# Start-up of the pipelined three-layer kernel reworked: block 1 staged in SBUF, most early layer-1 groups in whole fp32, split weight fold, later weight splitting, and warm-up matmuls

A Trainium2 kernel in raw Bass, reviewed for correctness before it was run.

## The reference

~~~python
import numpy as np
import jax
import jax.numpy as jnp
def _softmax(x, axis=-1):
    return jax.nn.softmax(x, axis=axis)
def _gelu(x):
    return jax.nn.gelu(x, approximate=True)
def _silu(x):
    return jax.nn.silu(x)
def _sigmoid(x):
    return jax.nn.sigmoid(x)
def _layernorm(x, axis=-1, eps=1e-05):
    m = jnp.mean(x, axis=axis, keepdims=True)
    v = jnp.var(x, axis=axis, keepdims=True)
    return (x - m) / jnp.sqrt(v + eps)
def _scatter_add(tgt, idx, src, axis=0):
    return tgt.at[idx].add(src)
def _segment_sum(src, seg, n):
    return jax.ops.segment_sum(src, seg, n)
kernel_name = 'mk_rec_standalone_d1_rec_r8_55eb64'
def setup_inputs(seed: int=0):
    np.random.seed(seed)
    _w = jnp.asarray
    def _rec_inputs():
        import jax
        import jax.numpy as jnp
        _rk = jax.random.key(seed)
        r_x = -0.000849101 + 1.0004 * jax.random.normal(jax.random.fold_in(_rk, 1), (512, 39, 16), jnp.float32)
        return r_x
    r_x = _rec_inputs()
    def _L0_rec_setup():
        import jax, jax.numpy as jnp
        import numpy as np
        LAYER_SIZES = [128, 128, 128]
        F0 = 39
        D = 16
        B = 256
        key = jax.random.key(seed)
        ks = jax.random.split(key, 4)
        field_nums = [F0, LAYER_SIZES[0] // 2, LAYER_SIZES[1] // 2]
        x = jax.random.normal(ks[0], (B, F0, D), dtype=jnp.float32)
        W0 = jax.random.normal(ks[1], (F0 * field_nums[0], LAYER_SIZES[0]), dtype=jnp.float32) * 0.05
        W1 = jax.random.normal(ks[2], (F0 * field_nums[1], LAYER_SIZES[1]), dtype=jnp.float32) * 0.05
        W2 = jax.random.normal(ks[3], (F0 * field_nums[2], LAYER_SIZES[2]), dtype=jnp.float32) * 0.05
        b0 = jnp.zeros((LAYER_SIZES[0],), jnp.float32)
        b1 = jnp.zeros((LAYER_SIZES[1],), jnp.float32)
        b2 = jnp.zeros((LAYER_SIZES[2],), jnp.float32)
        return {'x': x, 'W0': W0, 'W1': W1, 'W2': W2, 'b0': b0, 'b1': b1, 'b2': b2}
    _L0_rec_all = _L0_rec_setup()
    _L0_rec_in = {k: v for k, v in _L0_rec_all.items() if k in ('W0', 'W1', 'W2', 'b0', 'b1', 'b2')}
    del _L0_rec_all
    return {'r_x': r_x, 'L0_rec_W0': _L0_rec_in['W0'], 'L0_rec_W1': _L0_rec_in['W1'], 'L0_rec_W2': _L0_rec_in['W2'], 'L0_rec_b0': _L0_rec_in['b0'], 'L0_rec_b1': _L0_rec_in['b1'], 'L0_rec_b2': _L0_rec_in['b2']}
def reference(r_x, L0_rec_W0, L0_rec_W1, L0_rec_W2, L0_rec_b0, L0_rec_b1, L0_rec_b2):
    import jax
    import jax.numpy as jnp
    def _L0_rec_ref(x, W0, W1, W2, b0, b1, b2):
        import jax, jax.numpy as jnp
        import numpy as np
        LAYER_SIZES = [128, 128, 128]
        F0 = 39
        D = 16
        B = 256
        Ws = [W0, W1, W2]
        bs = [b0, b1, b2]
        h = x
        outs = []
        n_layers = len(LAYER_SIZES)
        for i, S in enumerate(LAYER_SIZES):
            Fk = h.shape[1]
            Wr = Ws[i].reshape(F0, Fk, S)
            out = jax.nn.relu(jnp.einsum('bfd,bgd,fgs->bsd', x, h, Wr) + bs[i][None, :, None])
            if i != n_layers - 1:
                h, direct = (out[:, :S // 2], out[:, S // 2:])
            else:
                direct = out
            outs.append(direct)
        result = jnp.concatenate(outs, axis=1)
        return jnp.sum(result, axis=-1)
    y = _L0_rec_ref(r_x, L0_rec_W0, L0_rec_W1, L0_rec_W2, L0_rec_b0, L0_rec_b1, L0_rec_b2)
    return y
_drawn_inputs = setup_inputs
def setup_inputs(seed=0):
    import zlib
    import numpy as np
    out = dict(_drawn_inputs(seed))
    spreads = {'L0_rec_b0': (0.0, 0.308), 'L0_rec_b1': (0.0, 0.481), 'L0_rec_b2': (0.0, 0.486)}
    factors = {}
    for name, (base, spread) in spreads.items():
        noise = np.random.default_rng([zlib.crc32(name.encode()), seed]).standard_normal(out[name].shape)
        drawn = base * np.exp(spread * noise) if base else spread * noise
        out[name] = jnp.asarray(drawn.astype(out[name].dtype))
    for name, factor in factors.items():
        out[name] = (out[name] * factor).astype(out[name].dtype)
    return out
~~~

## The kernel before

This version passed the check below.

~~~python
from contextlib import ExitStack
import concourse.bass as bass
from concourse import mybir
F32 = mybir.dt.float32
F32R = mybir.dt.float32r
ALU = mybir.AluOpType
ACT = mybir.ActivationFunctionType
AX_X = mybir.AxisListType.X
FIELDS = 39
DIM = 16
BATCH = 512
SIZE = 128
HALF = SIZE // 2
COLS = BATCH * DIM
N = 512
BLOCKS = COLS // N
PAIRS = BLOCKS // 2
BB = N // DIM
SHIFTS = FIELDS // 2 + 1
PER = 3
T0 = -(-SHIFTS // PER)
P0 = PER * FIELDS
P0_LAST = (SHIFTS - PER * (T0 - 1)) * FIELDS
T12 = -(-FIELDS // 2)
G = 2
TILES = (T0, T12, T12)
KINDS = ("WPWP", "PWPWPPVPPV", "PPWPVPPWPV")
G12 = len(KINDS[1])
SCHEDULE = "111112100122221001212222"
FIRST_0 = (1, 3, 0, 2)
SCHEDULE_0 = "111100001111112222222222"
SCHEDULE_1 = "111222222211000011111222"
RELU1_AT_1 = 3
WHOLE_RING, RAW_RING, HI_RING, LO_RING = 4, 4, 6, 4
V_LAG = 2
XREP_AT = 5
RELU0_AT = 21
RELU1_AT = 0
RELU2_AT = 3
SUM1_AT = 7
SUM2_AT = 8
assert KINDS[1][-1] == KINDS[2][-1] == "V"
def steps(schedule):
    seen, full = [0, 0, 0], []
    for c in schedule:
        layer = int(c)
        full.append((layer, seen[layer], KINDS[layer][seen[layer]]))
        seen[layer] += 1
    assert seen == [len(k) for k in KINDS]
    return full
STEP = steps(SCHEDULE)
BEGIN = {-1: [(0, g, "W") for g in range(len(KINDS[0]))],
         0: [(1, g, KINDS[1][g]) for g in FIRST_0] + steps(SCHEDULE_0)[len(FIRST_0):],
         1: steps(SCHEDULE_1)}
def order(j):
    if isinstance(j, int):
        return [e for e in BEGIN.get(j, STEP) if 0 <= j + (1, 0, -1)[e[0]] < BLOCKS]
    return STEP
def before(kinds, j, pos):
    here = sum(e[2] in kinds for e in order(j)[:pos])
    if isinstance(j, int):
        return here + sum(e[2] in kinds for i in range(-1, j) for e in order(i))
    return before(kinds, 1, 0) + (j - 1) * sum(e[2] in kinds for e in STEP) + here
def first_of(j, layer):
    return next(g for l, g, _ in order(j) if l == layer)
def tiles_of(layer, g):
    return range(G * g, min(G * g + G, TILES[layer]))
def rows_of(layer, t):
    if layer == 0:
        return P0 if t < T0 - 1 else P0_LAST
    return 128
def weight_places():
    place, n = {}, {"split": 0, "whole": 0}
    for layer, g, kind in sorted(STEP):
        for t in tiles_of(layer, g):
            if kind != "W":
                place[layer, t] = n["split"]
                n["split"] += 1
            elif layer:
                place[layer, t] = n["whole"]
                n["whole"] += 1
            else:
                place[layer, t] = t
    return place, n["split"], n["whole"]
PLACE, N_SPLIT, N_WHOLE = weight_places()
SPLIT_TILES = [[t for l, g, k in sorted(STEP) if l == layer and k != "W" for t in tiles_of(l, g)]
               for layer in range(3)]
SPLIT_FROM = [PLACE[layer, ts[0]] for layer, ts in enumerate(SPLIT_TILES)]
SPLIT_COUNT = [len(ts) for ts in SPLIT_TILES]
SPLIT0 = [(PLACE[0, tiles_of(0, g)[0]], tiles_of(0, g)) for g, k in enumerate(KINDS[0]) if k != "W"]
SPLIT2_BEFORE = (1, 6)
assert len(SPLIT0) > 0 and SPLIT_COUNT[1] <= 16 and SPLIT_COUNT[2] <= 16
def cin(nc, x, x0, w0a, w0b, w1, w2, w_rest, b, out):
    with ExitStack() as ctx:
        def sb(name, shape, dt=F32):
            return ctx.enter_context(nc.sbuf_tensor(name, shape, dt))
        def psum(name, shape):
            return ctx.enter_context(nc.psum_tensor(name, shape, F32))
        def sem(name):
            return ctx.enter_context(nc.semaphore(name))
        w0 = sb("w0", [128, T0, SIZE])
        w_whole = sb("w_whole", [128, N_WHOLE, SIZE])
        w_hi = sb("w_hi", [128, N_SPLIT, SIZE], F32R)
        w_lo = sb("w_lo", [128, N_SPLIT, SIZE], F32R)
        bias = sb("bias", [128, 3])
        xfirst = sb("xfirst", [128, 1 + T0, N])
        xshift = xfirst[0:P0, 1:1 + T0, :]
        xwide = sb("xwide", [128, 2, T12, N])
        z_whole = sb("z_whole", [128, WHOLE_RING, G, N])
        z_raw = sb("z_raw", [128, RAW_RING, G, N])
        z_hi = sb("z_hi", [128, HI_RING, G, N], F32R)
        z_lo = sb("z_lo", [128, LO_RING, G, N], F32R)
        direct = sb("direct", [128, 2, N])
        last = sb("last", [128, N])
        sums01 = sb("sums01", [128, BATCH])
        sums2 = sb("sums2", [128, BATCH])
        acc = [psum(f"acc{l}", [128, N]) for l in range(3)]
        h = [psum("h0", [128, N]), psum("h1", [128, N])]
        xrep_psum = psum("xrep_psum", [128, N])
        z_psum = psum("z_psum", [128, G, N])
        stage = [None, xwide[:, 1, T12 - 4:T12, :].rearrange("p a (b s) -> p (a b) s", s=SIZE),
                 xwide[:, 1, T12 - 8:T12 - 4, :].rearrange("p a (b s) -> p (a b) s", s=SIZE)]
        w0t = direct[:].rearrange("p a (b s) -> p (a b) s", s=SIZE)[:, 0:T0, :]
        w0_in = sem("w0_in")
        w0_folded = sem("w0_folded")
        w_staged = [None, sem("w1_staged"), sem("w2_staged")]
        w_whole_in = sem("w_whole_in")
        w_hi_made = sem("w_hi_made")
        w_lo_made = sem("w_lo_made")
        w1_lo_made = sem("w1_lo_made")
        w2_lo_made = sem("w2_lo_made")
        bias_in = sem("bias_in")
        xfirst_in = sem("xfirst_in")
        xfirst_head_in = [sem("xfirst_head_in0"), sem("xfirst_head_in1")]
        xw_in = [[sem(f"xw_in{p}_{g}") for g in range(G12)] for p in range(2)]
        made = {k: sem(f"z_made_{k}") for k in "WPV"}
        hi_made = sem("hi_made")
        lo_made = {"P": sem("lo_made_P"), "V": sem("lo_made_V")}
        whole_used = sem("whole_used")
        split_used = sem("split_used")
        xrep_ready = sem("xrep_ready")
        h_ready = [sem("h0_ready"), sem("h1_ready")]
        acc_read = [sem(f"acc_read{l}") for l in range(3)]
        summed = sem("summed")
        out_sent = sem("out_sent")
        def step_of(pair, par):
            return 2 * pair + 1 + par
        def slot(kinds, pair, par, pos, ring):
            j = step_of(pair, par)
            return before(kinds, j if isinstance(j, int) else 3 + par, pos) % ring
        for kinds, ring in (("W", WHOLE_RING), ("P", RAW_RING), ("PV", HI_RING), ("PV", LO_RING)):
            assert 2 * sum(e[2] in kinds for e in STEP) % ring == 0
        def place_of(j, layer):
            return [e[:2] for e in order(j)].index((layer, len(KINDS[layer]) - 1))
        def made_all(j, layer):
            at = place_of(j, layer)
            kind = order(j)[at][2]
            return made[kind], before(kind, j, at) + 1
        def ready(eng, semaphore, value):
            if not isinstance(value, int) or value > 0:
                eng.wait_ge(semaphore, value)
        def take(eng, z, hi, lo, layer, g):
            n = len(tiles_of(layer, g))
            rows = P0 if layer == 0 else 128
            if layer and g == G12 - 1:
                under = slice(HALF, 128)
                eng.tensor_tensor(lo[:, 0:n - 1, :], z[:, 0:n - 1, :], hi[:, 0:n - 1, :].bitcast(F32), ALU.subtract)
                return eng.tensor_tensor(hi[under, n - 1, :], z[under, n - 1, :], hi[under, n - 1, :].bitcast(F32),
                                         ALU.subtract)
            return eng.tensor_tensor(lo[0:rows, 0:n, :], z[0:rows, 0:n, :], hi[0:rows, 0:n, :].bitcast(F32),
                                     ALU.subtract)
        block = ctx.enter_context(nc.Block())
        @block.sync
        def _(sp):
            def load_first(j, landed, slots=range(1 + T0)):
                src = bass.AP(x0.tensor, x0.offset + 128 * (1 + T0) * N * j + N * slots[0],
                              [[(1 + T0) * N, 128], [1, len(slots) * N]])
                sp.dma_start(xfirst[:, slots[0]:slots[-1] + 1, :], src).then_inc(landed, 16)
            def load_wide(j, half, g):
                src = bass.AP(x.tensor, x.offset + 128 * T12 * N * j + 128 * G * N * g, [[G * N, 128], [1, G * N]])
                sp.dma_start(xwide[:, half, G * g:G * (g + 1), :], src).then_inc(xw_in[half][g], 16)
            def refill(pair, par):
                j = step_of(pair, par)
                for pos, (layer, g, kind) in enumerate(order(j)):
                    if layer == 0 and g == len(KINDS[0]) - 1 and not (isinstance(j, int) and j + 2 >= BLOCKS):
                        sp.wait_ge(*made_all(j, 0))
                        load_first(j + 2, xfirst_in)
                    if layer == 2 and not (isinstance(j, int) and j + 1 >= BLOCKS):
                        sp.wait_ge(made[kind], before(kind, j, pos) + 1)
                        load_wide(j + 1, par, g)
            load_first(0, xfirst_head_in[0], range(0, 1 + G))
            sp.dma_start(w0[:], w0a).then_inc(w0_in, 16)
            sp.dma_start(w0t, w0b).then_inc(w0_in, 16)
            load_first(0, xfirst_head_in[1], range(1 + G, 1 + 2 * G))
            sp.dma_start(bias[:], b).then_inc(bias_in, 16)
            load_first(0, xfirst_in, range(1 + 2 * G, 1 + T0))
            sp.dma_start(stage[1][:, 0:SPLIT_COUNT[1], :], w1).then_inc(w_staged[1], 16)
            sp.dma_start(w_whole[:], w_rest).then_inc(w_whole_in, 16)
            for g in FIRST_0:
                load_wide(0, 0, g)
            sp.wait_ge(*made_all(-1, 0))
            load_first(1, xfirst_in)
            for g in range(4, 6):
                load_wide(0, 0, g)
            sp.dma_start(stage[2][:, 0:SPLIT_COUNT[2], :], w2).then_inc(w_staged[2], 16)
            for g in range(6, G12):
                load_wide(0, 0, g)
            for g in range(G12 - 4):
                load_wide(1, 1, g)
            sp.wait_ge(*made_all(0, 0))
            load_first(2, xfirst_in)
            sp.wait_ge(w1_lo_made, 1)
            sp.wait_ge(w2_lo_made, 1)
            for g in range(G12 - 4, G12):
                load_wide(1, 1, g)
            for par in range(2):
                refill(0, par)
            with sp.Fori(1, PAIRS - 2) as pair:
                for par in range(2):
                    refill(pair, par)
            for par in range(2):
                refill(PAIRS - 2, par)
            done = BATCH - BB
            sp.wait_ge(summed, 2 * BLOCKS - 1)
            sp.dma_start(out[0:HALF, :], sums01[HALF:SIZE, :]).then_inc(out_sent, 16)
            sp.dma_start(out[HALF:SIZE, :], sums01[0:HALF, :]).then_inc(out_sent, 16)
            sp.dma_start(out[SIZE:2 * SIZE, 0:done], sums2[:, 0:done]).then_inc(out_sent, 16)
            sp.wait_ge(summed, 2 * BLOCKS)
            sp.dma_start(out[SIZE:2 * SIZE, done:BATCH], sums2[:, done:BATCH]).then_inc(out_sent, 16)
            sp.wait_ge(out_sent, 64)
        @block.vector
        def _(dve):
            def products(pair, par, pos):
                j = step_of(pair, par)
                layer, g, kind = order(j)[pos]
                n = len(tiles_of(layer, g))
                rows = P0 if layer == 0 else 128
                if layer == 0:
                    if g == 0:
                        dve.wait_ge(xrep_ready, j + 2)
                    if isinstance(j, int) and j == -1:
                        if g < len(xfirst_head_in):
                            dve.wait_ge(xfirst_head_in[g], 16)
                        elif g == len(xfirst_head_in):
                            dve.wait_ge(xfirst_in, 16)
                    elif g == 0:
                        dve.wait_ge(xfirst_in, 16 * (j + 2))
                    in0 = xrep_psum[0:P0, None, :].to_broadcast([P0, n, N])
                    in1 = xshift[:, G * g:G * g + n, :]
                elif layer == 1:
                    if g == first_of(j, 1):
                        dve.wait_ge(h_ready[0], 2 * (j + 1))
                    dve.wait_ge(xw_in[1 - par][g], 16 * (pair + par + 1))
                    in0 = h[0][:, None, :].to_broadcast([128, n, N])
                    in1 = xwide[:, 1 - par, G * g:G * g + n, :]
                else:
                    if g == 0:
                        dve.wait_ge(h_ready[1], 2 * j)
                    in0 = h[1][:, None, :].to_broadcast([128, n, N])
                    in1 = xwide[:, par, G * g:G * g + n, :]
                number = before(kind, j, pos)
                if kind == "W":
                    ready(dve, whole_used, number - WHOLE_RING + 1)
                    dst = z_whole[0:rows, slot("W", pair, par, pos, WHOLE_RING), 0:n, :]
                elif kind == "P":
                    ready(dve, lo_made["P"], number - RAW_RING + 1)
                    dst = z_raw[0:rows, slot("P", pair, par, pos, RAW_RING), 0:n, :]
                else:
                    ready(dve, lo_made["V"], number)
                    dst = z_psum[0:rows, 0:n, :]
                nc.vector.tensor_tensor(dst, in0, in1, ALU.mult).then_inc(made[kind], 1)
            def subtract(pair, par, pos):
                j = step_of(pair, par)
                layer, g, _ = order(j)[pos]
                number = before("PV", j, pos)
                dve.wait_ge(hi_made, number + 1)
                ready(dve, split_used, number - LO_RING + 1)
                take(nc.vector, z_psum,
                     z_hi[:, slot("PV", pair, par, pos, HI_RING)],
                     z_lo[:, slot("PV", pair, par, pos, LO_RING)], layer, g).then_inc(lo_made["V"], 1)
            def sum_direct(j, half):
                dve.wait_ge(acc_read[1], j + 1)
                nc.vector.tensor_reduce(sums01[:, bass.ds(BB * j, BB)],
                                        direct[:, half, :].rearrange("p (b d) -> p b d", d=DIM),
                                        AX_X, ALU.add).then_inc(summed, 1)
            def sum_last(j):
                dve.wait_ge(acc_read[2], j + 1)
                nc.vector.tensor_reduce(sums2[:, bass.ds(BB * j, BB)],
                                        last[:].rearrange("p (b d) -> p b d", d=DIM),
                                        AX_X, ALU.add).then_inc(summed, 1)
            def step(pair, par):
                j = step_of(pair, par)
                late = []
                if (not isinstance(j, int) or j > 1) and order(j - 1)[-1][2] == "V":
                    late.append((V_LAG - 1, pair + par - 1, 1 - par, len(order(j - 1)) - 1))
                for pos, (layer, g, kind) in enumerate(order(j)):
                    while late and (kind == "V" or pos > late[0][0]):
                        subtract(*late.pop(0)[1:])
                    if pos == SUM1_AT and not (isinstance(j, int) and j < 1):
                        sum_direct(j - 1, par)
                    if pos == SUM2_AT and not (isinstance(j, int) and j < 2):
                        sum_last(j - 2)
                    products(pair, par, pos)
                    if kind == "V":
                        late.append((pos + V_LAG, pair, par, pos))
                kept = order(j)[-1][2] == "V" and not (isinstance(j, int) and j == 0)
                for p in late[:-1] if kept else late:
                    subtract(*p[1:])
            products(-1, 0, 0)
            dve.wait_ge(w0_in, 32)
            nc.vector.tensor_tensor(w0[:], w0[:], w0t, ALU.add).then_inc(w0_folded, 1)
            for pos in range(1, len(order(-1))):
                products(-1, 0, pos)
            step(-1, 1)
            a, n = SPLIT_FROM[2], SPLIT_COUNT[2]
            dve.wait_ge(w_hi_made, len(SPLIT0) + 2)
            nc.vector.tensor_tensor(w_lo[:, a:a + n, :], stage[2][:, 0:n, :], w_hi[:, a:a + n, :].bitcast(F32),
                                    ALU.subtract).then_inc(w2_lo_made, 1)
            for par in range(2):
                step(0, par)
            with dve.Fori(1, PAIRS - 1) as pair:
                for par in range(2):
                    step(pair, par)
            for par in range(2):
                step(PAIRS - 1, par)
            subtract(PAIRS - 1, 1, len(order(BLOCKS)) - 1)
            sum_last(BLOCKS - 1)
        @block.gpsimd
        def _(pool):
            def subtract(pair, par, pos):
                j = step_of(pair, par)
                layer, g, _ = order(j)[pos]
                number = before("PV", j, pos)
                pool.wait_ge(hi_made, number + 1)
                ready(pool, split_used, number - LO_RING + 1)
                take(nc.gpsimd, z_raw[:, slot("P", pair, par, pos, RAW_RING)],
                     z_hi[:, slot("PV", pair, par, pos, HI_RING)],
                     z_lo[:, slot("PV", pair, par, pos, LO_RING)], layer, g).then_inc(lo_made["P"], 1)
            def step(pair, par):
                j = step_of(pair, par)
                for pos, (layer, g, kind) in enumerate(order(j)):
                    if kind == "P":
                        subtract(pair, par, pos)
            def split(raw, a, n, rows, hi_count):
                pool.wait_ge(w_hi_made, hi_count)
                return nc.gpsimd.tensor_tensor(w_lo[0:rows, a:a + n, :], raw, w_hi[0:rows, a:a + n, :].bitcast(F32),
                                               ALU.subtract)
            for i, (a, ts) in enumerate(SPLIT0):
                split(w0[0:P0, ts[0]:ts[-1] + 1, :], a, len(ts), P0, i + 1).then_inc(w_lo_made, 1)
            split(stage[1][:, 0:SPLIT_COUNT[1], :], SPLIT_FROM[1], SPLIT_COUNT[1], 128,
                  len(SPLIT0) + 1).then_inc(w1_lo_made, 1)
            step(-1, 1)
            for par in range(2):
                step(0, par)
            with pool.Fori(1, PAIRS - 1) as pair:
                for par in range(2):
                    step(pair, par)
            for par in range(2):
                step(PAIRS - 1, par)
        @block.tensor
        def _(pe):
            def contract(pair, par, pos):
                j = step_of(pair, par)
                layer, g, kind = order(j)[pos]
                ts = tiles_of(layer, g)
                last_g = g == len(KINDS[layer]) - 1
                first_g = g == first_of(j, layer)
                dst = acc[layer][:, :]
                number = before(kind, j, pos)
                def matmul(w, z, t, first, final):
                    rows = rows_of(layer, t)
                    place = t if w is w0 else PLACE[layer, t]
                    return nc.tensor.matmul(dst, w[0:rows, place, :], z[0:rows, t - G * g, :],
                                            start=first and first_g and t == G * g,
                                            stop=final and t == TILES[layer] - 1)
                if first_g:
                    if layer == 2 and isinstance(j, int) and j == 1:
                        pe.wait_ge(w2_lo_made, 1)
                    ready(pe, acc_read[layer], j + (1, 0, -1)[layer])
                if kind == "W":
                    pe.wait_ge(made["W"], number + 1)
                    z = z_whole[:, slot("W", pair, par, pos, WHOLE_RING)]
                    for t in ts:
                        mm = matmul(w0 if layer == 0 else w_whole, z, t, True, True)
                    mm.then_inc(whole_used, 1)
                    return
                if isinstance(j, int) and j == 0:
                    if layer == 0:
                        pe.wait_ge(w_lo_made, len(SPLIT0))
                    else:
                        pe.wait_ge(w1_lo_made, 1)
                pe.wait_ge(hi_made, before("PV", j, pos) + 1)
                hi = z_hi[:, slot("PV", pair, par, pos, HI_RING)]
                stacked = ts[-1] if layer and last_g else None
                ts = [t for t in ts if t != stacked]
                for t in ts:
                    matmul(w_hi, hi, t, True, False)
                for t in ts:
                    matmul(w_lo, hi, t, False, False)
                pe.wait_ge(lo_made[kind], number + 1)
                lo = z_lo[:, slot("PV", pair, par, pos, LO_RING)]
                for t in ts:
                    mm = matmul(w_hi, lo, t, False, stacked is None)
                if stacked is not None:
                    matmul(w_hi, hi, stacked, False, False)
                    mm = matmul(w_lo, hi, stacked, False, True)
                mm.then_inc(split_used, 1)
            def step(pair, par):
                for pos in range(len(order(step_of(pair, par)))):
                    contract(pair, par, pos)
            pe.wait_ge(w0_folded, 1)
            step(-1, 0)
            pe.wait_ge(w_whole_in, 16)
            step(-1, 1)
            for par in range(2):
                step(0, par)
            with pe.Fori(1, PAIRS - 1) as pair:
                for par in range(2):
                    step(pair, par)
            for par in range(2):
                step(PAIRS - 1, par)
        @block.scalar
        def _(act):
            def high_part(pair, par, pos):
                j = step_of(pair, par)
                layer, g, kind = order(j)[pos]
                n = len(tiles_of(layer, g))
                rows = P0 if layer == 0 else 128
                act.wait_ge(made[kind], before(kind, j, pos) + 1)
                ready(act, split_used, before("PV", j, pos) - HI_RING + 1)
                if kind == "P":
                    src = z_raw[0:rows, slot("P", pair, par, pos, RAW_RING), 0:n, :]
                else:
                    src = z_psum[0:rows, 0:n, :]
                nc.scalar.copy(z_hi[0:rows, slot("PV", pair, par, pos, HI_RING), 0:n, :], src).then_inc(hi_made, 1)
            def relu(dst, src, layer, rows):
                return nc.scalar.activation(dst, src, ACT.Relu, bias=bias[rows, layer:layer + 1])
            def wait_acc(layer, j):
                at = place_of(j, layer)
                if order(j)[at][2] == "W":
                    act.wait_ge(whole_used, before("W", j, at) + 1)
                else:
                    act.wait_ge(split_used, before("PV", j, at) + 1)
            def copy_xrep(j):
                if isinstance(j, int) and j == -1:
                    act.wait_ge(xfirst_head_in[0], 16)
                else:
                    act.wait_ge(xfirst_in, 16 * (j + 2))
                if not isinstance(j, int) or j >= 0:
                    act.wait_ge(*made_all(j - 1, 0))
                nc.scalar.copy(xrep_psum[0:P0, :], xfirst[0:P0, 0, :]).then_inc(xrep_ready, 1)
            def relu0(j, half):
                wait_acc(0, j)
                if not isinstance(j, int) or j >= 0:
                    act.wait_ge(*made_all(j, 1))
                a = acc[0]
                relu(h[0][0:HALF, :], a[0:HALF, :], 0, slice(0, HALF)).then_inc(h_ready[0], 1)
                relu(h[0][HALF:, :], a[0:HALF, :], 0, slice(0, HALF)).then_inc(h_ready[0], 1)
                relu(direct[HALF:, half, :], a[HALF:, :], 0, slice(HALF, SIZE)).then_inc(acc_read[0], 1)
            def relu1(j, half):
                wait_acc(1, j - 1)
                if not isinstance(j, int) or j > 1:
                    act.wait_ge(*made_all(j - 1, 2))
                a = acc[1]
                relu(h[1][0:HALF, :], a[HALF:, :], 1, slice(HALF, SIZE)).then_inc(h_ready[1], 1)
                relu(h[1][HALF:, :], a[HALF:, :], 1, slice(HALF, SIZE)).then_inc(h_ready[1], 1)
                relu(direct[0:HALF, half, :], a[0:HALF, :], 1, slice(0, HALF)).then_inc(acc_read[1], 1)
            def relu2(j):
                wait_acc(2, j - 1)
                relu(last[:], acc[2][:, :], 2, slice(0, SIZE)).then_inc(acc_read[2], 1)
            def step(pair, par):
                j = step_of(pair, par)
                def has(low, high):
                    return not isinstance(j, int) or low <= j <= high
                for pos, (layer, g, kind) in enumerate(order(j)):
                    if (layer, g) == (0, 0) if isinstance(j, int) and j == 0 else \
                            pos == XREP_AT and has(0, BLOCKS - 2):
                        copy_xrep(j)
                    if pos == RELU0_AT and has(1, BLOCKS - 2):
                        relu0(j, par)
                    if pos == (RELU1_AT_1 if isinstance(j, int) and j == 1 else RELU1_AT) and has(1, BLOCKS):
                        relu1(j, par)
                    if pos == RELU2_AT and has(2, BLOCKS):
                        relu2(j)
                    if isinstance(j, int) and j == 0 and (layer, g) == SPLIT2_BEFORE:
                        split_layer(2)
                    if kind != "W":
                        high_part(pair, par, pos)
                if isinstance(j, int) and j == 0:
                    relu0(j, par)
            def split(raw, a, n, rows):
                nc.scalar.copy(w_hi[0:rows, a:a + n, :], raw).then_inc(w_hi_made, 1)
            def split_layer(layer):
                act.wait_ge(w_staged[layer], 16)
                split(stage[layer][:, 0:SPLIT_COUNT[layer], :], SPLIT_FROM[layer], SPLIT_COUNT[layer], 128)
            copy_xrep(-1)
            act.wait_ge(w0_folded, 1)
            for a, ts in SPLIT0:
                split(w0[0:P0, ts[0]:ts[-1] + 1, :], a, len(ts), P0)
            split_layer(1)
            act.wait_ge(bias_in, 16)
            relu0(-1, 0)
            step(-1, 1)
            for par in range(2):
                step(0, par)
            with act.Fori(1, PAIRS - 1) as pair:
                for par in range(2):
                    step(pair, par)
            for par in range(2):
                step(PAIRS - 1, par)
            relu2(BLOCKS + 1)
def kernel(r_x, L0_rec_W0, L0_rec_W1, L0_rec_W2, L0_rec_b0, L0_rec_b1, L0_rec_b2):
    import numpy as np
    import concourse.bacc as bacc
    from concourse.bass_utils import run_bass_kernel_spmd
    x = np.asarray(r_x).transpose(1, 0, 2).reshape(FIELDS, BLOCKS, N).transpose(1, 0, 2)
    w0 = np.asarray(L0_rec_W0).reshape(FIELDS, FIELDS, SIZE)
    w0a = np.zeros((128, T0, SIZE), np.float32)
    w0b = np.zeros((128, T0, SIZE), np.float32)
    f = np.arange(FIELDS)
    for s in range(SHIFTS):
        g = (f + s) % FIELDS
        rows = FIELDS * (s // T0) + f
        w0a[rows, s % T0] = w0[f, g]
        if s:
            w0b[rows, s % T0] = w0[g, f]
    pairs = [(t, T12 + t if t < T12 - 1 else t) for t in range(T12)]
    def tiled(w):
        w = w.reshape(FIELDS, HALF, SIZE)
        return w[pairs].reshape(T12, 128, SIZE).transpose(1, 0, 2)
    def some(w, layer, whole):
        return w[:, [t for g, k in enumerate(KINDS[layer]) if (k == "W") == whole for t in tiles_of(layer, g)]]
    def swapped(w):
        return np.concatenate([w[..., HALF:], w[..., :HALF]], axis=-1)
    w1 = tiled(swapped(np.asarray(L0_rec_W1)))
    w2 = tiled(np.asarray(L0_rec_W2))
    x0 = np.zeros((BLOCKS, 128, 1 + T0, N), np.float32)
    for a in range(PER):
        x0[:, FIELDS * a:FIELDS * (a + 1), 0] = x
        for t in range(T0):
            x0[:, FIELDS * a:FIELDS * (a + 1), 1 + t] = x[:, (f + T0 * a + t) % FIELDS]
    arrays = {
        "x": np.repeat(x[:, pairs].reshape(BLOCKS, G12, G, 2, N).transpose(0, 1, 3, 2, 4), HALF, axis=2),
        "x0": x0,
        "w0a": w0a,
        "w0b": w0b,
        "w1": some(w1, 1, False),
        "w2": some(w2, 2, False),
        "w_rest": np.concatenate([some(w1, 1, True), some(w2, 2, True)], axis=1),
        "b": np.stack([np.asarray(L0_rec_b0), swapped(np.asarray(L0_rec_b1)), np.asarray(L0_rec_b2)], axis=1),
    }
    arrays = {k: np.ascontiguousarray(v) for k, v in arrays.items()}
    nc = bacc.Bacc("TRN2", target_bir_lowering=False, num_devices=1,
                   dynamic_dma_scratch_size=1024)
    args = [nc.dram_tensor(k, v.shape, F32, kind="ExternalInput").ap() for k, v in arrays.items()]
    out = nc.dram_tensor("out", (2 * SIZE, BATCH), F32, kind="ExternalOutput").ap()
    cin(nc, *args, out)
    r = run_bass_kernel_spmd(nc, [arrays], core_ids=[0])
    return np.ascontiguousarray(r.results[0]["out"].T)
~~~

## The change

The change shortens the pipeline's start. TensorE is warmed with zero matmuls while the first loads land. The layer-0 weight fold is cut in two so the first contraction begins sooner, and block 1's layer-0 operands go into a still unused part of `xwide`. In step 0 all layer-0 groups and nine of the ten layer-1 groups run as whole fp32 products, the normally split layer-1 groups among them using raw weights from the staging area. The hi/lo split of the layer-2 weights then moves off the early critical path into step 1.

~~~diff
--- before.py
+++ after.py
@@ -26,14 +26,15 @@
 TILES = (T0, T12, T12)
 KINDS = ("WPWP", "PWPWPPVPPV", "PPWPVPPWPV")
 G12 = len(KINDS[1])
 SCHEDULE = "111112100122221001212222"
-FIRST_0 = (1, 3, 0, 2)
-SCHEDULE_0 = "111100001111112222222222"
-SCHEDULE_1 = "111222222211000011111222"
-RELU1_AT_1 = 3
+ORDER_1_0 = ((1, "W"), (3, "W"), (0, "W"), (2, "W"), (4, "W"), (5, "W"), (6, "W"), (7, "W"), (8, "W"), (9, "V"))
+SCHEDULE_1 = "000011111211222211212222"
+RELU1_AT_1 = 4
+SPLIT2_AT_1, LOW2_AT_1 = 6, 7
 WHOLE_RING, RAW_RING, HI_RING, LO_RING = 4, 4, 6, 4
 V_LAG = 2
+WARM = 14
 XREP_AT = 5
 RELU0_AT = 21
 RELU1_AT = 0
 RELU2_AT = 3
@@ -49,9 +50,9 @@
     assert seen == [len(k) for k in KINDS]
     return full
 STEP = steps(SCHEDULE)
 BEGIN = {-1: [(0, g, "W") for g in range(len(KINDS[0]))],
-         0: [(1, g, KINDS[1][g]) for g in FIRST_0] + steps(SCHEDULE_0)[len(FIRST_0):],
+         0: [(0, g, "W") for g in range(len(KINDS[0]))] + [(1, g, k) for g, k in ORDER_1_0],
          1: steps(SCHEDULE_1)}
 def order(j):
     if isinstance(j, int):
         return [e for e in BEGIN.get(j, STEP) if 0 <= j + (1, 0, -1)[e[0]] < BLOCKS]
@@ -87,9 +88,10 @@
                for layer in range(3)]
 SPLIT_FROM = [PLACE[layer, ts[0]] for layer, ts in enumerate(SPLIT_TILES)]
 SPLIT_COUNT = [len(ts) for ts in SPLIT_TILES]
 SPLIT0 = [(PLACE[0, tiles_of(0, g)[0]], tiles_of(0, g)) for g, k in enumerate(KINDS[0]) if k != "W"]
-SPLIT2_BEFORE = (1, 6)
+FOLD = (range(0, G), range(G, T0))
+assert sorted(g for g, _ in ORDER_1_0) == list(range(G12))
 assert len(SPLIT0) > 0 and SPLIT_COUNT[1] <= 16 and SPLIT_COUNT[2] <= 16
 def cin(nc, x, x0, w0a, w0b, w1, w2, w_rest, b, out):
     with ExitStack() as ctx:
         def sb(name, shape, dt=F32):
@@ -109,8 +111,9 @@
         z_whole = sb("z_whole", [128, WHOLE_RING, G, N])
         z_raw = sb("z_raw", [128, RAW_RING, G, N])
         z_hi = sb("z_hi", [128, HI_RING, G, N], F32R)
         z_lo = sb("z_lo", [128, LO_RING, G, N], F32R)
+        zeros = sb("zeros", [128, N], F32R)
         direct = sb("direct", [128, 2, N])
         last = sb("last", [128, N])
         sums01 = sb("sums01", [128, BATCH])
         sums2 = sb("sums2", [128, BATCH])
@@ -119,10 +122,11 @@
         xrep_psum = psum("xrep_psum", [128, N])
         z_psum = psum("z_psum", [128, G, N])
         stage = [None, xwide[:, 1, T12 - 4:T12, :].rearrange("p a (b s) -> p (a b) s", s=SIZE),
                  xwide[:, 1, T12 - 8:T12 - 4, :].rearrange("p a (b s) -> p (a b) s", s=SIZE)]
+        xsecond = xwide[:, 1, 0:1 + T0, :]
         w0t = direct[:].rearrange("p a (b s) -> p (a b) s", s=SIZE)[:, 0:T0, :]
-        w0_in = sem("w0_in")
+        w0_in = [sem("w0_in0"), sem("w0_in1")]
         w0_folded = sem("w0_folded")
         w_staged = [None, sem("w1_staged"), sem("w2_staged")]
         w_whole_in = sem("w_whole_in")
         w_hi_made = sem("w_hi_made")
@@ -131,8 +135,9 @@
         w2_lo_made = sem("w2_lo_made")
         bias_in = sem("bias_in")
         xfirst_in = sem("xfirst_in")
         xfirst_head_in = [sem("xfirst_head_in0"), sem("xfirst_head_in1")]
+        xsecond_in = [sem("xsecond_in0"), sem("xsecond_in1")]
         xw_in = [[sem(f"xw_in{p}_{g}") for g in range(G12)] for p in range(2)]
         made = {k: sem(f"z_made_{k}") for k in "WPV"}
         hi_made = sem("hi_made")
         lo_made = {"P": sem("lo_made_P"), "V": sem("lo_made_V")}
@@ -141,8 +146,10 @@
         xrep_ready = sem("xrep_ready")
         h_ready = [sem("h0_ready"), sem("h1_ready")]
         acc_read = [sem(f"acc_read{l}") for l in range(3)]
         summed = sem("summed")
+        zero_set = sem("zero_set")
+        zeros_made = sem("zeros_made")
         out_sent = sem("out_sent")
         def step_of(pair, par):
             return 2 * pair + 1 + par
         def slot(kinds, pair, par, pos, ring):
@@ -171,12 +178,12 @@
                                      ALU.subtract)
         block = ctx.enter_context(nc.Block())
         @block.sync
         def _(sp):
-            def load_first(j, landed, slots=range(1 + T0)):
+            def load_first(j, landed, slots=range(1 + T0), tile=xfirst):
                 src = bass.AP(x0.tensor, x0.offset + 128 * (1 + T0) * N * j + N * slots[0],
                               [[(1 + T0) * N, 128], [1, len(slots) * N]])
-                sp.dma_start(xfirst[:, slots[0]:slots[-1] + 1, :], src).then_inc(landed, 16)
+                sp.dma_start(tile[:, slots[0]:slots[-1] + 1, :], src).then_inc(landed, 16)
             def load_wide(j, half, g):
                 src = bass.AP(x.tensor, x.offset + 128 * T12 * N * j + 128 * G * N * g, [[G * N, 128], [1, G * N]])
                 sp.dma_start(xwide[:, half, G * g:G * (g + 1), :], src).then_inc(xw_in[half][g], 16)
             def refill(pair, par):
@@ -187,32 +194,38 @@
                         load_first(j + 2, xfirst_in)
                     if layer == 2 and not (isinstance(j, int) and j + 1 >= BLOCKS):
                         sp.wait_ge(made[kind], before(kind, j, pos) + 1)
                         load_wide(j + 1, par, g)
-            load_first(0, xfirst_head_in[0], range(0, 1 + G))
-            sp.dma_start(w0[:], w0a).then_inc(w0_in, 16)
-            sp.dma_start(w0t, w0b).then_inc(w0_in, 16)
+            for k, ts in enumerate(FOLD):
+                sp.dma_start(w0[:, ts[0]:ts[-1] + 1, :], w0a[:, ts[0]:ts[-1] + 1, :]).then_inc(w0_in[k], 16)
+                sp.dma_start(w0t[:, ts[0]:ts[-1] + 1, :], w0b[:, ts[0]:ts[-1] + 1, :]).then_inc(w0_in[k], 16)
+                if k == 0:
+                    load_first(0, xfirst_head_in[0], range(0, 1 + G))
             load_first(0, xfirst_head_in[1], range(1 + G, 1 + 2 * G))
             sp.dma_start(bias[:], b).then_inc(bias_in, 16)
             load_first(0, xfirst_in, range(1 + 2 * G, 1 + T0))
+            load_first(1, xsecond_in[0], range(0, 1 + G), xsecond)
+            load_first(1, xsecond_in[1], range(1 + G, 1 + T0), xsecond)
+            load_wide(0, 0, ORDER_1_0[0][0])
+            sp.dma_start(w_whole[:], w_rest).then_inc(w_whole_in, 16)
+            load_wide(0, 0, ORDER_1_0[1][0])
             sp.dma_start(stage[1][:, 0:SPLIT_COUNT[1], :], w1).then_inc(w_staged[1], 16)
-            sp.dma_start(w_whole[:], w_rest).then_inc(w_whole_in, 16)
-            for g in FIRST_0:
+            for g, _ in ORDER_1_0[2:]:
                 load_wide(0, 0, g)
             sp.wait_ge(*made_all(-1, 0))
-            load_first(1, xfirst_in)
-            for g in range(4, 6):
-                load_wide(0, 0, g)
+            load_first(2, xfirst_in)
+            sp.wait_ge(*made_all(0, 0))
+            for g in range(2):
+                load_wide(1, 1, g)
             sp.dma_start(stage[2][:, 0:SPLIT_COUNT[2], :], w2).then_inc(w_staged[2], 16)
-            for g in range(6, G12):
-                load_wide(0, 0, g)
-            for g in range(G12 - 4):
+            for g in range(2, G12 - 4):
                 load_wide(1, 1, g)
-            sp.wait_ge(*made_all(0, 0))
-            load_first(2, xfirst_in)
             sp.wait_ge(w1_lo_made, 1)
+            sp.wait_ge(whole_used, before("W", 1, 0))
+            for g in range(G12 - 2, G12):
+                load_wide(1, 1, g)
             sp.wait_ge(w2_lo_made, 1)
-            for g in range(G12 - 4, G12):
+            for g in range(G12 - 4, G12 - 2):
                 load_wide(1, 1, g)
             for par in range(2):
                 refill(0, par)
             with sp.Fori(1, PAIRS - 2) as pair:
@@ -235,19 +248,26 @@
                 layer, g, kind = order(j)[pos]
                 n = len(tiles_of(layer, g))
                 rows = P0 if layer == 0 else 128
                 if layer == 0:
-                    if g == 0:
-                        dve.wait_ge(xrep_ready, j + 2)
                     if isinstance(j, int) and j == -1:
                         if g < len(xfirst_head_in):
                             dve.wait_ge(xfirst_head_in[g], 16)
                         elif g == len(xfirst_head_in):
                             dve.wait_ge(xfirst_in, 16)
+                    elif isinstance(j, int) and j == 0:
+                        if g < len(xsecond_in):
+                            dve.wait_ge(xsecond_in[g], 16)
                     elif g == 0:
-                        dve.wait_ge(xfirst_in, 16 * (j + 2))
-                    in0 = xrep_psum[0:P0, None, :].to_broadcast([P0, n, N])
-                    in1 = xshift[:, G * g:G * g + n, :]
+                        dve.wait_ge(xrep_ready, j)
+                        dve.wait_ge(xfirst_in, 16 * (j + 1))
+                    if isinstance(j, int) and j < 1:
+                        tile = xfirst if j < 0 else xsecond
+                        in0 = tile[0:P0, 0:1, :].to_broadcast([P0, n, N])
+                        in1 = tile[0:P0, 1 + G * g:1 + G * g + n, :]
+                    else:
+                        in0 = xrep_psum[0:P0, None, :].to_broadcast([P0, n, N])
+                        in1 = xshift[:, G * g:G * g + n, :]
                 elif layer == 1:
                     if g == first_of(j, 1):
                         dve.wait_ge(h_ready[0], 2 * (j + 1))
                     dve.wait_ge(xw_in[1 - par][g], 16 * (pair + par + 1))
@@ -299,24 +319,35 @@
                     if pos == SUM1_AT and not (isinstance(j, int) and j < 1):
                         sum_direct(j - 1, par)
                     if pos == SUM2_AT and not (isinstance(j, int) and j < 2):
                         sum_last(j - 2)
+                    if isinstance(j, int) and j == 1 and pos == LOW2_AT_1:
+                        a, n = SPLIT_FROM[2], SPLIT_COUNT[2]
+                        dve.wait_ge(w_hi_made, len(SPLIT0) + 2)
+                        nc.vector.tensor_tensor(w_lo[:, a:a + n, :], stage[2][:, 0:n, :],
+                                                w_hi[:, a:a + n, :].bitcast(F32), ALU.subtract).then_inc(w2_lo_made, 1)
                     products(pair, par, pos)
                     if kind == "V":
                         late.append((pos + V_LAG, pair, par, pos))
                 kept = order(j)[-1][2] == "V" and not (isinstance(j, int) and j == 0)
                 for p in late[:-1] if kept else late:
                     subtract(*p[1:])
+            def fold(k):
+                ts = FOLD[k]
+                dve.wait_ge(w0_in[k], 32)
+                part = w0[:, ts[0]:ts[-1] + 1, :]
+                nc.vector.tensor_tensor(part, part, w0t[:, ts[0]:ts[-1] + 1, :], ALU.add).then_inc(w0_folded, 1)
+            zero = z_whole[:, WHOLE_RING - 1, 0, :]
+            nc.vector.memset(zero, 0.0).then_inc(zero_set, 1)
+            dve.wait_ge(zero_set, 1)
+            nc.vector.tensor_copy(zeros[:], zero).then_inc(zeros_made, 1)
+            dve.wait_ge(zeros_made, 1)
+            fold(0)
             products(-1, 0, 0)
-            dve.wait_ge(w0_in, 32)
-            nc.vector.tensor_tensor(w0[:], w0[:], w0t, ALU.add).then_inc(w0_folded, 1)
+            fold(1)
             for pos in range(1, len(order(-1))):
                 products(-1, 0, pos)
             step(-1, 1)
-            a, n = SPLIT_FROM[2], SPLIT_COUNT[2]
-            dve.wait_ge(w_hi_made, len(SPLIT0) + 2)
-            nc.vector.tensor_tensor(w_lo[:, a:a + n, :], stage[2][:, 0:n, :], w_hi[:, a:a + n, :].bitcast(F32),
-                                    ALU.subtract).then_inc(w2_lo_made, 1)
             for par in range(2):
                 step(0, par)
             with dve.Fori(1, PAIRS - 1) as pair:
                 for par in range(2):
@@ -368,9 +399,9 @@
                 dst = acc[layer][:, :]
                 number = before(kind, j, pos)
                 def matmul(w, z, t, first, final):
                     rows = rows_of(layer, t)
-                    place = t if w is w0 else PLACE[layer, t]
+                    place = t if w is w0 else PLACE[layer, t] - (SPLIT_FROM[1] if w is stage[1] else 0)
                     return nc.tensor.matmul(dst, w[0:rows, place, :], z[0:rows, t - G * g, :],
                                             start=first and first_g and t == G * g,
                                             stop=final and t == TILES[layer] - 1)
                 if first_g:
@@ -379,17 +410,20 @@
                     ready(pe, acc_read[layer], j + (1, 0, -1)[layer])
                 if kind == "W":
                     pe.wait_ge(made["W"], number + 1)
                     z = z_whole[:, slot("W", pair, par, pos, WHOLE_RING)]
+                    w = w0 if layer == 0 else w_whole
+                    if layer and KINDS[layer][g] != "W":
+                        pe.wait_ge(w_staged[1], 16)
+                        w = stage[1]
                     for t in ts:
-                        mm = matmul(w0 if layer == 0 else w_whole, z, t, True, True)
+                        mm = matmul(w, z, t, True, True)
                     mm.then_inc(whole_used, 1)
                     return
-                if isinstance(j, int) and j == 0:
-                    if layer == 0:
-                        pe.wait_ge(w_lo_made, len(SPLIT0))
-                    else:
-                        pe.wait_ge(w1_lo_made, 1)
+                if isinstance(j, int) and (layer, j) == (0, 1):
+                    pe.wait_ge(w_lo_made, len(SPLIT0))
+                if isinstance(j, int) and (layer, j) == (1, 0):
+                    pe.wait_ge(w1_lo_made, 1)
                 pe.wait_ge(hi_made, before("PV", j, pos) + 1)
                 hi = z_hi[:, slot("PV", pair, par, pos, HI_RING)]
                 stacked = ts[-1] if layer and last_g else None
                 ts = [t for t in ts if t != stacked]
@@ -407,10 +441,16 @@
                 mm.then_inc(split_used, 1)
             def step(pair, par):
                 for pos in range(len(order(step_of(pair, par)))):
                     contract(pair, par, pos)
+            pe.wait_ge(zeros_made, 1)
+            for _ in range(WARM):
+                nc.tensor.matmul(acc[2][:, :], zeros[:, 0:SIZE], zeros[:], start=True, stop=True)
             pe.wait_ge(w0_folded, 1)
-            step(-1, 0)
+            contract(-1, 0, 0)
+            pe.wait_ge(w0_folded, 2)
+            for pos in range(1, len(order(-1))):
+                contract(-1, 0, pos)
             pe.wait_ge(w_whole_in, 16)
             step(-1, 1)
             for par in range(2):
                 step(0, par)
@@ -441,13 +481,10 @@
                     act.wait_ge(whole_used, before("W", j, at) + 1)
                 else:
                     act.wait_ge(split_used, before("PV", j, at) + 1)
             def copy_xrep(j):
-                if isinstance(j, int) and j == -1:
-                    act.wait_ge(xfirst_head_in[0], 16)
-                else:
-                    act.wait_ge(xfirst_in, 16 * (j + 2))
-                if not isinstance(j, int) or j >= 0:
+                act.wait_ge(xfirst_in, 16 * (j + 1))
+                if not isinstance(j, int) or j > 1:
                     act.wait_ge(*made_all(j - 1, 0))
                 nc.scalar.copy(xrep_psum[0:P0, :], xfirst[0:P0, 0, :]).then_inc(xrep_ready, 1)
             def relu0(j, half):
                 wait_acc(0, j)
@@ -472,35 +509,34 @@
                 j = step_of(pair, par)
                 def has(low, high):
                     return not isinstance(j, int) or low <= j <= high
                 for pos, (layer, g, kind) in enumerate(order(j)):
-                    if (layer, g) == (0, 0) if isinstance(j, int) and j == 0 else \
-                            pos == XREP_AT and has(0, BLOCKS - 2):
+                    if pos == XREP_AT and has(2, BLOCKS - 2):
                         copy_xrep(j)
                     if pos == RELU0_AT and has(1, BLOCKS - 2):
                         relu0(j, par)
                     if pos == (RELU1_AT_1 if isinstance(j, int) and j == 1 else RELU1_AT) and has(1, BLOCKS):
                         relu1(j, par)
                     if pos == RELU2_AT and has(2, BLOCKS):
                         relu2(j)
-                    if isinstance(j, int) and j == 0 and (layer, g) == SPLIT2_BEFORE:
+                    if isinstance(j, int) and j == 1 and pos == SPLIT2_AT_1:
                         split_layer(2)
                     if kind != "W":
                         high_part(pair, par, pos)
                 if isinstance(j, int) and j == 0:
+                    copy_xrep(1)
                     relu0(j, par)
             def split(raw, a, n, rows):
                 nc.scalar.copy(w_hi[0:rows, a:a + n, :], raw).then_inc(w_hi_made, 1)
             def split_layer(layer):
                 act.wait_ge(w_staged[layer], 16)
                 split(stage[layer][:, 0:SPLIT_COUNT[layer], :], SPLIT_FROM[layer], SPLIT_COUNT[layer], 128)
-            copy_xrep(-1)
-            act.wait_ge(w0_folded, 1)
+            act.wait_ge(w0_folded, 2)
             for a, ts in SPLIT0:
                 split(w0[0:P0, ts[0]:ts[-1] + 1, :], a, len(ts), P0)
-            split_layer(1)
             act.wait_ge(bias_in, 16)
             relu0(-1, 0)
+            split_layer(1)
             step(-1, 1)
             for par in range(2):
                 step(0, par)
             with act.Fori(1, PAIRS - 1) as pair:
~~~

## The check

The check is the build for the chip, then a run in the instruction-level simulator with its race detector on. The run must end, and the outputs must be finite and agree with the reference within bounds. The ways it can end:

A. it passes
B. a data race: two accesses to the same memory (SBUF, PSUM or DRAM) that nothing orders, a PSUM bank conflict among them
C. a semaphore race: a wait that different increments can meet, or an increment or clear that is not ordered with a wait and can change what the wait sees
D. deadlock or hang: instructions wait on each other for ever, whether the build finds the cycle, the simulator stops, or the run times out
E. NaN or inf turns up in an output or on the way
F. wrong values: finite, but they differ from the reference by more than the check allows
G. a read of memory that was never written or still holds another tile's data, or an access out of bounds
H. the build refuses the kernel: no space, an operand or instruction that the hardware rules do not allow, or a check of the builder such as low-precision accumulation
I. the chip stops the program with an error

## The review, before the run

**Counts before the loop.** Step -1 has 4 W groups. Step 0 has 13 W and 1 V, so 17 W, 0 P and 1 V precede step 1. `SCHEDULE_1` holds 4, 10 and 10 entries, so later steps still add 6 W, 14 P and 4 V. Over a pair that is 12 W, 28 P and 36 PV, which rings of 4, 4, 6 and 4 divide. Slots and thresholds both come from `before`, so they follow the new start.

**`xwide` half 1 (least trusted place).** `xsecond` covers tiles 0–7, `stage[2]` tiles 12–15, `stage[1]` tiles 16–19.
- `xsecond` is read only by DVE. SP waits `made_all(0, 0)`, which is W ≥ 8, before loading wide groups 0–3 over it.
- `stage[1]` now has three readers: ACT, Pool and PE. SP waits `w1_lo_made` (Pool, itself behind ACT through `w_hi_made`). It then waits `whole_used` ≥ `before("W", 1, 0)` = 17, which covers the last direct PE read. Groups 8 and 9 load after that.
- `stage[2]` is read by ACT, then DVE. `w2_lo_made` gates groups 6 and 7.

**`xfirst` and xrep.** Block 0's tail brings `xfirst_in` to 16 and block 2 brings it to 32, so block b ≥ 2 lands at 16·b. Both `copy_xrep(j)` and the products wait 16·(j+1), which matches. `copy_xrep(1)` is the first increment of `xrep_ready`, and products wait for j. Block 2 overwrites `xfirst` only after W ≥ 4, and only DVE read block 0. Block 3's load follows step 1's products, which waited for ACT's copy.

**Fold.** Each `w0_in[k]` gets two DMAs and a wait of 32. PE needs `w0_folded` 1 for tiles 0–1 and 2 for the rest. ACT waits 2 before it splits `w0` or writes `direct`, which holds `w0t`.

**Raw weights.** `PLACE[1, t] - SPLIT_FROM[1]` runs 0–15, in the order of `some(w1, 1, False)`. The `w is stage[1]` test holds because the same list element is passed. Group 9 must stay split: tile 19 duplicates a field in both halves, and a whole product would count it twice. `(9, "V")` keeps it so. The start flag goes to group 1 through `first_of`, and stop goes to tile 19.

**Deadlock in step 1.**
- DVE position 7 waits `acc_read[1]` ≥ 1 and `w_hi_made` ≥ 4.
- ACT supplies these at positions 4 and 6. It needs `split_used` ≥ 1, which comes from step 0's V group.
- DVE subtracts that group at the end of step 0, since `kept` is false for j = 0.
- `w2_lo_made` comes at DVE position 7. PE needs it at position 9, and SP needs it before group 6, used at position 11.
- The subtract at position 14 needs `split_used` ≥ 5, which is PE through position 6. The one at position 18 needs 8, which is PE through position 10. No cycle appears.

**PSUM.** The banks are three `acc`, two `h`, one xrep and two `z_psum`, which makes eight. Warm-up writes `acc[2]` with start set, and layer 2 later starts again on the same in-order engine. The first `acc[2]` read is in step 2. PE in step 0 waits `acc_read[0]` ≥ 1, and in step 1 it waits 2. ACT rewrites `h[0]` only after `made["V"]` ≥ 1.

**Warm-up operands.** `zeros` is written as F32R by `tensor_copy` and read after `zeros_made`. Its source, `z_whole` slot 3, is rewritten only after DVE waited for the copy. Nothing unwritten is read.

**Shapes.** Both SBUF inputs of the new layer-0 products start at partition 0. The size-1 broadcast axis matches the earlier `None` axis.

**Space.** The tensors total about 227,872 bytes per partition. The Trainium skill's SBUF page gives 224 KiB active, which is 229,376 bytes. After the 1,024-byte scratch about 480 bytes remain. That is tight but fits, unless the builder reserves more than a few small constants.

**Numerics.** Step 0 uses full fp32 products where it used split ones, so accuracy should not fall.

Chances: A 86%, B 3%, C 1%, D 3%, E 1%, F 2%, G 1%, H 3%, I 0%.

Forecast: A

## The result

The version passed the check. It also gave the right result on a Trainium2 chip.

## Which parts matter

Each of these was run through the same check:

- the change without its part at lines 372 to 449 (from `place = t if w is w0 else PLACE[layer, t]`) of the kernel before: was refused by the build ("IndexError: index 8 for dimension 1 is out of range [0, 8) for [128, 8, 128]. Note bass does not support negative indexing. /   line 445, in _: step(-1, 1) /   line 441, in step: contract(pair, par, pos)")

## Why

**Raw layer-1 weights.** Step 0 runs layer-1 groups that are normally split as `"W"`, so PE must take their weights from `stage[1]`. The new code sets `w = stage[1]` after `pe.wait_ge(w_staged[1], 16)` and indexes `PLACE[layer, t] - (SPLIT_FROM[1] if w is stage[1] else 0)`.

One run with a part left out decides this place. Without the changes at lines 372 to 449, the build stops with "index 8 for dimension 1 is out of range [0, 8) for [128, 8, 128]". The number can be counted:
- `w_whole` holds 8 tiles.
- Layer 0 has three split tiles, so `SPLIT_FROM[1]` is 3.
- Groups 0, 2 and 4 then have split places 3–4, 5–6 and 7–8, and group 4's second tile is index 8.

The places 3 to 7 before it are inside `w_whole`, so those matmuls would have built with the wrong weights. The range check caught the slip only because a later place ran over. That run says nothing about the waits and warm-up matmuls in the same part, because the build never finished.

**`xwide` half 1 used three ways.** `xsecond` is tiles 0–7, `stage[2]` is tiles 12–15 and `stage[1]` is tiles 16–19.
- Wide groups 0 and 1, and later 2 and 3, load over `xsecond` after `sp.wait_ge(*made_all(0, 0))`. That is the eighth W product, the last read of `xsecond`.
- Groups 8 and 9 load over `stage[1]` after `w1_lo_made` and after `sp.wait_ge(whole_used, before("W", 1, 0))`. The value is 4 + 13 = 17, and the seventeenth W is group 8, the last raw read by PE. With `w1_lo_made` alone, nothing would order PE's raw reads before the refill, which is a race (not run).
- Groups 6 and 7 load over `stage[2]` after `w2_lo_made`.

**The moved layer-2 split.** In `SCHEDULE_1`, wide group 6 is consumed at position 11. DVE makes the low part at `LOW2_AT_1`, position 7, which comes earlier in its code. If the low part came after position 11, DVE would wait there for `xw_in[1][6]`. SP would be waiting for `w2_lo_made`, which DVE signals only later, so both would hang (not run). ACT reaches `SPLIT2_AT_1`, position 6, after `relu1` at position 4. That `relu1` needs step 0's split group, whose subtract DVE issues at the end of step 0, because `kept` is false for j = 0.

**`xfirst_in`.** Block 1 no longer passes through `xfirst`. The semaphore therefore reads 16 after block 0's tail and 32 after block 2. `16 * (j + 1)` asks for 32 at j = 1. The old `16 * (j + 2)` would ask for 48. That count comes from block 3's load, which waits for step 1's layer-0 products, and those products stand behind the wait: a hang (not run).

**Group 9.** Tile 19 holds the same field in both halves, and only the split path gives the halves different contents. `(9, "V")` keeps that path. As `"W"` the field would count twice and give wrong values (not run).

**Space.** The tensors sum to about 227,872 bytes per partition, and the build accepted them with `zeros` added.

**What stays open.** The pass and the right result on the chip support the whole. No run that got past the build leaves out a wait, so which waits are strictly needed is argued from the code. Nothing shown measures whether the start-up became faster.

## On a chip

The result was also right on a Trainium2 chip, so the values are not left open there; whether the `WARM` matmuls bring TensorE to its full clock before the first contraction is. The Trainium skill's page on TensorE says the clock is released by activity over a free-running window of about 3.4 µs, and no timing is shown.

## The review in hindsight

The review forecast A, and that was right. Two steps decided it. It counted the start-up per kind, "17 W, 0 P and 1 V precede step 1". It then matched every tile range of `xwide` half 1 to the last reader and to the wait in front of the refill, including PE as the new third reader of `stage[1]`.

It also checked the raw-weight index: "`PLACE[1, t] - SPLIT_FROM[1]` runs 0–15, in the order of `some(w1, 1, False)`". That is the place where the left-out run stopped. The deadlock paragraph used real numbers, 5 and 8 for `split_used`, and both follow from `SCHEDULE_1`, `KINDS`, the one split group of step 0 and `LO_RING`.

There is one small gap. The review never mentions that PE's wait on `w_lo_made` moved from step 0 to step 1, `(layer, j) == (0, 1)`. The move is right, because layer 0 has no split group in step 0 any more. It deserved a line, since a wait behind a branch that is no longer reached disappears silently.

On space it rightly kept a few percent for H: about 480 bytes were free, and the pages do not state what else the builder reserves.

## What to carry to other kernels

When a change lets a group take a different path for one trip, check that the operand table and the index base change with it. A run above shows that the old index left the tensor at place 8, while by count the places 3 to 7 before it were in range and wrong. When a staging area gains a reader, list every reader again and find, for each of them, the wait that covers its last read before the area is refilled. When a load leaves a shared counting semaphore, recount every threshold on it.
